# A change to a kernel

A Trainium2 kernel in raw Bass. Each change is traced through the code before it is run; then its result is given, and at the end why.

## The inputs

From the reference program:

~~~python
kernel_name = 'mk_adj_resnorm_d2_adj_r2_095f83'
~~~

The reference program's inputs, by name, type and shape:

~~~text
x: float32 [32, 256, 128]
adj: float32 [256, 256]
L0_gnn_W1: float32 [128, 128]
L0_gnn_b1: float32 [128]
L0_gnn_W2: float32 [128, 128]
L0_gnn_b2: float32 [128]
L1_gnn_Wg0: float32 [128, 128]
L1_gnn_bg0: float32 [128]
L1_gnn_Wg1: float32 [128, 128]
L1_gnn_bg1: float32 [128]
L1_gnn_Wih: float32 [4, 512, 128]
L1_gnn_Whh: float32 [4, 512, 128]
L1_gnn_bih: float32 [4, 512]
L1_gnn_bhh: float32 [4, 512]
~~~

## The kernel

This version passes the check below. Parts that the changes do not touch are left out, as marked.

~~~python
from contextlib import ExitStack
import concourse.bass as bass
from concourse import mybir
ALU = mybir.AluOpType
ACT = mybir.ActivationFunctionType
F32 = mybir.dt.float32
AX_X = mybir.AxisListType.X
P = 128
T = 2
N = T * P
LN_EPS = 1e-5
TINY = 1e-30
POINTS = 7
ROUNDS = 6
BIG = 1e38
FLOOR = 1e-37
DEFLATE = 8.0 * 2.0 ** -24
class Chain:
    def __init__(self, engine, sem, base=0):
        self.engine, self.sem, self.base, self.n = engine, sem, base, 0
    def post(self, ins):
        self.n += 1
        ins.then_inc(self.sem, 1)
    def wait(self, n):
        self.engine.wait_ge(self.sem, self.base + n)
    def __call__(self, ins):
        self.n += 1
        ins.then_inc(self.sem, 1)
        self.engine.wait_ge(self.sem, self.base + self.n)
def spectral_lstm_kernel(nc, x, adj, W1, b1, W2, b2, Wg0, bg0, Wg1, bg1, Wih, Whh, bih, bhh, out):
    B = x.shape[0]
    with ExitStack() as ctx:
        def sb(name, shape, dt=F32):
            return ctx.enter_context(nc.sbuf_tensor(name, shape, dt))
        def sem(name):
            return ctx.enter_context(nc.semaphore(name))
        banks = [ctx.enter_context(nc.psum_tensor(f"bank{i}", [P, 512], F32)) for i in range(8)]
        GR = 4
        H = P // 2
# ... lines 40 to 44 left out
        A = sb("A", [P, T, N + 1])
        I_vec = sb("I_vec", [P, T, N + 1])
        I_ = I_vec[:, :, 0:N]
# ... lines 48 to 52 left out
        QT = sb("QT", [P, T, N])
# ... lines 54 to 56 left out
        U = sb("U", [P, T, N])
        UT = sb("UT", [P, T, N])
        S = sb("S", [P, T, N])
# ... lines 60 to 70 left out
        NB = sb("NB", [P, N])
        junk = sb("junk", [P, T, N])
        Aa = sb("Aa", [P, T])
        VP = [sb(f"VP{i}", [P, 4, T]) for i in range(2)]
# ... lines 75 to 84 left out
        F = GR * POINTS
        GRID = H * F
# ... lines 87 to 112 left out
        Z = sb("Z", [P, T, N])
        ZT = sb("ZT", [P, T, N])
# ... lines 115 to 124 left out
        D = P
        C = B // 8
        CHUNKS = B // C
        CW = C * D
        xs = sb("xs", [P, T, B * D])
        G = sb("G", [P, T, B * D])
# ... lines 131 to 140 left out
        WT = [sb("WihT", [P, 16, P]), sb("WhhT", [P, 16, P])]
# ... lines 142 to 152 left out
        MV = sb("MV", [P, T, B, 2])
# ... lines 154 to 157 left out
        def tiles(flat):
            return flat.rearrange("p (t n) -> p t n", t=T)
        def sequences(flat):
            return flat.rearrange("p (c n) -> p c n", c=C)
# ... lines 162 to 178 left out
        JOBS = []
# ... lines 180 to 187 left out
        NJ = len(JOBS)
        GATES = [3 if s_ == 0 else 4 for _, s_, _, _, _ in JOBS]
        NG = sum(GATES)
        PAIRS = CHUNKS // 2
        def jobs_before(i, k, s):
            return i * 2 * NJ + 2 * k + s
        def acts_before(i, k, s):
            return i * 2 * NG + 2 * sum(GATES[:k]) + s * GATES[k]
        def prods_before(i, k, s):
            later = [2 if step else 0 for _, step, _, _, _ in JOBS]
            return i * 2 * sum(later) + 2 * sum(later[:k]) + s * later[k]
        def shaped(flat, shape):
            n = 1
            for k in shape:
                n *= k
            return flat[:, 0:n] if len(shape) == 1 else flat[:, 0:n].rearrange("p (c w) -> p c w", c=shape[0])
# ... lines 204 to 230 left out
        p_ready = sem("p_ready")
# ... lines 232 to 245 left out
        v_kept = sem("v_kept")
        cols_ready = sem("cols_ready")
        (lead_ready, sign_ready, signed_ready, nb_ready, h_ready, rh_ready, minus_ready, k_ready, g_ready,
         s2_ready, half_done) = [
# ... lines 250 to 274 left out
        PHASES = [(k, k + N // 8, k) for k in range(0, N, N // 8)]
        def qtmp_before(j, t0):
            return j * 2 if t0 == 0 else j + P
        MS_FIRST = 2 * (P - 1) + 10
        MS_LINKS = MS_FIRST + 3
        QC = P // 4
        def pivots_done(i):
            return 2 + 2 * i
        W_LOADS = 8
        CONSTS = 8 + POINTS
# ... lines 285 to 309 left out
        def _(pool):
# ... lines 311 to 343 left out
            for j0, j1, c0 in PHASES:
                t0 = c0 // P
                with pool.Fori(j0, j1) as j:
                    for t in range(t0, T):
                        pool.wait_ge(qtmp_ready, 1 + qtmp_before(j, t0) + t - t0 + 1)
                        nc.gpsimd.tensor_tensor(QT[:, t, :], QT[:, t, :], qtmp[:, t, :],
                                                ALU.add).then_inc(QT_done, 1)
# ... lines 351 to 372 left out
        def _(act):
# ... lines 374 to 383 left out
            for j0, j1, c0 in PHASES:
                t0 = c0 // P
                with act.Fori(j0 // 2, j1 // 2) as half_j:
                    for odd in range(2):
# ... lines 388 to 392 left out
                        for src, dst in ((A, col_A), (I_vec, col_I), (below, col_below)):
                            ins = nc.scalar.activation(dst[:, t0:T], src[:, t0:T, bass.ds(j + 1, 1)].squeeze(2),
                                                       ACT.Copy)
                        ins.then_inc(cols_ready, 1)
                        act.wait_ge(nrv_ready, n)
                        act.wait_ge(qrow_ready, act.snap(half_j * 2 + (odd + 2)))
                        act.wait_ge(QT_done, qtmp_before(j, t0) + 1)
                        for t in range(t0, T):
                            nc.scalar.activation(qtmp[:, t, :], banks[5][:, 0:N], ACT.Copy,
                                                 scale=parts_of[1 - odd][:, 0, t:t + 1]).then_inc(qtmp_ready, 1)
# ... lines 403 to 468 left out
        def _(pe):
# ... lines 470 to 483 left out
            for k in range(8):
# ... lines 485 to 490 left out
                ins.then_inc(wT_ready, 1)
            def over_rows(out_ap, lhs, rhs, t0):
                for t in range(t0, T):
                    ins = nc.tensor.matmul(out_ap, lhs(t), rhs(t), start=(t == t0), stop=(t == T - 1))
                return ins
            pe.wait_ge(deg_ready, 1)
# ... lines 497 to 503 left out
            for j0, j1, c0 in PHASES:
                t0, w = c0 // P, N - c0
                with pe.Fori(j0 // 2, j1 // 2) as half_j:
                    for odd in range(2):
# ... lines 508 to 510 left out
                        over_rows(banks[odd][:, 0:w + 1], lambda t: I_vec[:, t, N:N + 1].to_broadcast([P, P]),
                                  lambda t: I_vec[:, t, c0:N + 1], t0).then_inc(arow_ready, 1)
                        pe.wait_ge(v_kept, n)
                        pe.wait_ge(QT_done, qtmp_before(j, t0) + 1)
                        over_rows(banks[5][:, 0:N], lambda t: VP[1 - odd][:, 0, t:t + 1].to_broadcast([P, P]),
                                  lambda t: QT[:, t, :], t0).then_inc(qrow_ready, 1)
                        pe.wait_ge(p_ready, n)
                        over_rows(banks[2][:, 0:w + 1], lambda t: VP[odd][:, 1, t:t + 1].to_broadcast([P, P]),
                                  lambda t: I_vec[:, t, c0:N + 1], t0).then_inc(prow_ready, 1)
            pe.wait_ge(diag_ready, 1)
            for t in range(T):
# ... lines 522 to 525 left out
            with pe.Fori(0, CHUNKS) as c:
                for t in range(T):
                    pe.wait_ge(xst_ready, c * T + t + 1)
                    for b in range(C):
                        ins = nc.tensor.transpose(banks[1 + t][:, b * P:(b + 1) * P], xst[:, t, b * P:(b + 1) * P],
                                                  ident[:])
                    ins.then_inc(xT_ready, 1)
                for t in range(T):
                    pe.wait_ge(xT_saved, c * T + t + 1)
                    if t == 0:
                        pe.wait_ge(G_saved, 1 + c * T)
                    for b in range(C):
                        ins = nc.tensor.matmul(banks[3 + t][:, b * P:(b + 1) * P], xT[:, t, b * P:(b + 1) * P],
                                               W1s[:], start=True, stop=True)
                    ins.then_inc(G_ready, 1)
            pe.wait_ge(G_saved, 1 + CHUNKS * T)
            def search_products(n):
                pe.wait_ge(last_ready, n)
                nc.tensor.matmul(banks[6][:, 0:F], swap[:], last[:], start=True, stop=True).then_inc(partner_ready, 1)
                pe.wait_ge(count_ready, n)
                nc.tensor.matmul(banks[7][:, 0:F], pair[:], cnt[:], start=True, stop=True).then_inc(total_ready, 1)
            search_products(1)
            pe.wait_ge(spread_ready, 1)
            for k in range(4):
                nc.tensor.matmul(banks[k][:, 0:GRID // 4], ones[:],
                                 spread_cnt[:, k * (H // 4):(k + 1) * (H // 4), :].rearrange("p h f -> p (h f)"),
                                 start=True, stop=True).then_inc(allcnt_ready, 1)
            with pe.Fori(0, ROUNDS - 1) as r:
                search_products(pe.snap(r + 2))
            pe.wait_ge(q_ready, 1)
            for k in range(2):
                nc.tensor.matmul(banks[6 + k][:, :], swap[:], q4[:, k * 512:(k + 1) * 512], start=True,
                                 stop=True).then_inc(qswap_ready, 1)
            pe.wait_ge(amax_ready, 2)
            nc.tensor.matmul(banks[0][:, 0:2], ones[:], pv[:, 0:2], start=True, stop=True).then_inc(alam_ready, 1)
            pe.wait_ge(Z_ready, T)
            for t in range(T):
                for s in range(T):
                    ins = nc.tensor.transpose(banks[t][:, s * P:(s + 1) * P], Z[:, s, t * P:(t + 1) * P], ident[:])
                ins.then_inc(ZT_ready, 1)
            pe.wait_ge(ZT_saved, 2)
            def square(bank, lhsT, rhs):
                for m in range(T):
                    for k in range(T):
                        ins = nc.tensor.matmul(banks[bank][:, m * N:(m + 1) * N], lhsT[:, k, m * P:(m + 1) * P],
                                               rhs[:, k, :], start=(k == 0), stop=(k == T - 1))
                return ins
            square(2, QT, ZT).then_inc(Uraw_ready, 1)
            square(3, ZT, QT).then_inc(Uraw_ready, 1)
            pe.wait_ge(Uraw_saved, 2)
            square(4, U, U).then_inc(gram_ready, 1)
            pe.wait_ge(gram_saved, 1)
            square(5, UT, Xp).then_inc(U_ready, 1)
            square(6, Xp, UT).then_inc(U_ready, 1)
            pe.wait_ge(U_saved, 2)
            with pe.Fori(0, PAIRS) as i:
                pe.wait_ge(aggb_ready, 1 + i * (2 * T))
                for s in range(2):
                    for m in range(T):
                        for k in range(T):
                            ins = nc.tensor.matmul(banks[4 * s + m][:, :], U[:, k, m * P:(m + 1) * P],
                                                   G[:, k, bass.ds(i * (2 * CW) + s * CW, CW)], start=(k == 0),
                                                   stop=(k == T - 1))
                        ins.then_inc(agg_ready, 1)
                pe.wait_ge(y_used, 1 + i * (2 * T))
                for s in range(2):
                    pe.wait_ge(relu_ready, (i * 2 + s + 1) * T)
                    for b in range(C):
                        o = banks[4 * s + 2 + b // 2][:, b % 2 * N:(b % 2 + 1) * N]
                        for k in range(T):
                            ins = nc.tensor.matmul(o, rls[s][:, k, b * P:(b + 1) * P], UT[:, k, :], start=(k == 0),
                                                   stop=(k == T - 1))
                        if b % 2:
                            ins.then_inc(ur_ready, 1)
                for s in range(2):
                    pe.wait_ge(ur_saved, (i * 2 + s + 1) * T)
                    for t in range(T):
                        for b in range(C):
                            ins = nc.tensor.matmul(banks[4 * s + 2 + t][:, b * P:(b + 1) * P],
                                                   urTs[s][:, b, t * P:(t + 1) * P], W2s[:], start=True, stop=True)
                        ins.then_inc(y_ready, 1)
            def gate_products(k, s, which, rhs, start, stop):
                wd, step, _, _, shape = JOBS[k]
                for g_ in (0, 2, 1, 3):
                    if g_ == 1 and step == 0:
                        continue
                    ins = nc.tensor.matmul(shaped(banks[4 * s + g_][:, :], shape),
                                           WT[which][:, 4 * (wd - 1) + g_, :], rhs, start=start, stop=stop)
                return ins
            def times_adj(src, s, done):
                for b in range(C):
                    o = banks[4 * s + 2 + b // 2][:, b % 2 * N:(b % 2 + 1) * N]
                    for k in range(T):
                        ins = nc.tensor.matmul(o, src[:, k, b * P:(b + 1) * P], adjT[:, k, :], start=(k == 0),
                                               stop=(k == T - 1))
                    if b % 2:
                        ins.then_inc(done, 1)
            with pe.Fori(0, PAIRS) as i:
                for s in range(2):
                    pe.wait_ge(x1s_ready, (i * 2 + s + 1) * T)
                    times_adj(x1c[s], s, ax_ready)
                for s in range(2):
                    pe.wait_ge(ax_saved, (i * 2 + s + 1) * T)
                    pe.wait_ge(x2_ready, 1 + i * (2 * T))
                    for t in range(T):
                        for b in range(C):
                            ins = nc.tensor.matmul(banks[4 * s + t][:, b * P:(b + 1) * P],
                                                   axT[s][:, b, t * P:(t + 1) * P], Wg0s[:], start=True, stop=True)
                        ins.then_inc(h1_ready, 1)
                for s in range(2):
                    pe.wait_ge(h1_saved, (i * 2 + s + 1) * T)
                    times_adj(h1[s], s, ah_ready)
                for s in range(2):
                    pe.wait_ge(ah_saved, (i * 2 + s + 1) * T)
                    for t in range(T):
                        nc.tensor.matmul(banks[4 * s + t][:, :], Wg1s[:],
                                         ahT[s][:, 2 * t:2 * t + 2, :].rearrange("p c n -> p (c n)"),
                                         start=True, stop=True).then_inc(h2_ready, 1)
                for k, (wd, step, seq, _, shape) in enumerate(JOBS):
                    for s in range(2):
                        if k == 0:
                            pe.wait_ge(h2_saved, (i * 2 + s + 1) * T)
                        else:
                            pe.wait_ge(act_done, acts_before(i, k - 1, s) + GATES[k - 1])
                        if k >= 2 and step == 0:
                            pe.wait_ge(hid_ready, jobs_before(i, k - 1, s) + 1)
                        ins = gate_products(k, s, 0, seq(hc[s]), True, step == 0)
                        if step > 0:
                            pe.wait_ge(hid_ready, jobs_before(i, k - 1, s) + 1)
                            ins = gate_products(k, s, 1, shaped(hid[s], shape), False, True)
                        ins.then_inc(gates_ready, 1)
                for s in range(2):
                    pe.wait_ge(hid_ready, jobs_before(i, NJ - 1, s) + 1)
                    for t in range(T):
                        for b in range(C):
                            ins = nc.tensor.transpose(banks[4 * s + t][:, b * P:(b + 1) * P],
                                                      hc[s][:, b, t * P:(t + 1) * P], ident[:])
                        ins.then_inc(hT_ready, 1)
        @block.vector
        def _(dve):
            V = nc.vector
            link = Chain(dve, dve_link)
            dve.wait_ge(consts, CONSTS)
            dve.wait_ge(loaded_adj, 16)
            for t in range(T):
                dve.wait_ge(adjT_ready, t + 1)
                V.tensor_copy(adjT[:, t, :], banks[t][:, 0:N]).then_inc(adjT_saved, 1)
            dve.wait_ge(adjT_saved, T)
            link(V.tensor_tensor(S[:], adj_sb[:], adjT[:], ALU.add))
            V.tensor_scalar(S[:], S[:], 0.5, None, ALU.mult).then_inc(S_ready, 1)
            dve.wait_ge(S_ready, 1)
            V.tensor_tensor(msk[:], S[:], I_, ALU.mult).then_inc(S_ready, 1)
            dve.wait_ge(colsum_ready, 1)
            link(V.tensor_copy(rowD[:], banks[3][:, 0:N]))
            link(V.scalar_tensor_tensor(out=rowA[:], in0=banks[2][:, 0:N], scalar=2.0, in1=rowD[:],
                                        op0=ALU.mult, op1=ALU.subtract))
            V.tensor_scalar(rowB[:], rowA[:], TINY, None, ALU.max).then_inc(deg_ready, 1)
            dve.wait_ge(gw_loaded, 64)
            V.tensor_tensor(bstage[:, 0, :], bstage[:, 0, :], bstage[:, 1, :], ALU.add).then_inc(bias_ready, 1)
            dve.wait_ge(degroot_ready, 1)
            link(V.reciprocal(rowD[:], rowC[:]))
            link(V.tensor_tensor(rowD[:], rowD[:], rowB[:], ALU.mult))
            link(V.tensor_tensor(rowC[:], rowC[:], rowD[:], ALU.add))
            link(V.tensor_scalar(rowC[:], rowC[:], 0.5, None, ALU.mult))
            link(V.reciprocal(rowD[:], rowC[:]))
            link(V.tensor_scalar(rowB[:], rowA[:], 0.0, None, ALU.is_gt))
            link(V.tensor_tensor(rowD[:], rowD[:], rowB[:], ALU.mult))
            for t in range(T):
                link(V.tensor_tensor(wk[:, t, :], I_[:, t, :], rowD[:], ALU.mult))
                link(V.tensor_reduce(dinv_col[:, t:t + 1], wk[:, t, :], AX_X, ALU.add))
                link(V.tensor_tensor(wk[:, t, :], I_[:, t, :], rowA[:], ALU.mult))
                link(V.tensor_tensor(wk[:, t, :], wk[:, t, :], S[:, t, :], ALU.subtract))
                link(V.scalar_tensor_tensor(out=A[:, t, 0:N], in0=wk[:, t, :], scalar=dinv_col[:, t:t + 1],
                                            in1=rowD[:], op0=ALU.mult, op1=ALU.mult))
            link(V.tensor_reduce(sm[:, 0:1], below[:, 0, 0:N], AX_X, ALU.add))
            link(V.tensor_scalar(sm[:, 1:2], lower_half[:], -1.0, float(H), ALU.add, ALU.mult))
            for g in range(GR):
                link(V.tensor_scalar(eigidx[:, g:g + 1], sm[:, 0:1], sm[:, 1:2], float(g * H), ALU.add, ALU.add))
            link(V.memset(A[:, :, N:N + 1], 0.0))
            V.tensor_tensor(vec_col, A[:, :, 0], below[:, :, 0], ALU.mult).then_inc(a_ready, 1)
            for j0, j1, c0 in PHASES:
                t0, w = c0 // P, N - c0
                ts = slice(t0, T)
                with dve.Fori(j0 // 2, j1 // 2) as half_j:
                    for odd in range(2):
                        j = half_j * 2 + odd
                        n, n1 = dve.snap(j + 1), dve.snap(j + 2)
                        arow = banks[odd]
                        prow = banks[2]
                        lead = bass.ds(j + 1 - c0, 1)
                        parts, vp = parts_of[odd], VP[odd]
                        a_lead, nb, v_lead = leads[:, 0:1], leads[:, 1:2], leads[:, 2:3]
                        dve.wait_ge(arow_ready, n)
                        V.tensor_scalar(sigma, arow[:, w:w + 1], TINY, None, ALU.max).then_inc(sigma_ready, 1)
                        V.tensor_scalar(a_lead, arow[:, lead], 1.0, None, ALU.mult).then_inc(lead_ready, 1)
                        dve.wait_ge(A_done, n)
                        def times_column(t):
                            V.tensor_tensor_reduce(out=junk[:, t, 0:w], in0=A[:, t, c0:N], in1=arow[:, 0:w],
                                                   scale=1.0, scalar=0.0, op0=ALU.mult, op1=ALU.add,
                                                   accum_out=Aa[:, t:t + 1])
                        times_column(t0)
                        dve.wait_ge(qrow_ready, n)
                        dve.wait_ge(qtmp_ready, 1 + qtmp_before(j, t0))
                        dve.wait_ge(lead_ready, n)
                        V.tensor_scalar(sgh[:], a_lead, 0.0, -0.5, ALU.is_ge, ALU.add).then_inc(sign_ready, 1)
                        dve.wait_ge(root_ready, n)
                        V.reciprocal(sm[:, 0:1], root)
                        dve.wait_ge(sign_ready, n)
                        V.tensor_tensor(signed_sr[:], sr[:], sgh[:].to_broadcast([P, 2]), ALU.mult).then_inc(signed_ready, 1)
                        if t0 == 0:
                            times_column(1)
                        dve.wait_ge(cols_ready, n)
                        dve.wait_ge(signed_ready, n)
                        V.scalar_tensor_tensor(out=nb, in0=sm[:, 0:1], scalar=signed_sr[:, 0:1],
                                               in1=signed_sr[:, 1:2], op0=ALU.mult, op1=ALU.add).then_inc(nb_ready, 1)
                        V.tensor_scalar(minus_flag[:], sigma, TINY, -1.0, ALU.is_gt, ALU.mult)
                        dve.wait_ge(nb_ready, n)
                        V.scalar_tensor_tensor(out=vec_col[:, ts], in0=col_I[:, ts], scalar=nb, in1=vec_col[:, ts],
                                               op0=ALU.mult, op1=ALU.add).then_inc(v_ready, 1)
                        V.scalar_tensor_tensor(out=vp[:, 1, ts], in0=col_A[:, ts], scalar=nb, in1=Aa[:, ts],
                                               op0=ALU.mult, op1=ALU.add).then_inc(p_ready, 1)
                        V.scalar_tensor_tensor(out=sm[:, 2:3], in0=a_lead, scalar=nb, in1=sigma,
                                               op0=ALU.mult, op1=ALU.add).then_inc(h_ready, 1)
                        dve.wait_ge(v_ready, n)
                        V.tensor_scalar(vp[:, 0, ts], vec_col[:, ts], 1.0, None, ALU.mult).then_inc(v_kept, 1)
                        dve.wait_ge(h_ready, n)
                        V.reciprocal(sm[:, 3:4], sm[:, 2:3]).then_inc(rh_ready, 1)
                        V.tensor_tensor(v_lead, a_lead, nb, ALU.add)
                        dve.wait_ge(v_kept, n1)
                        V.tensor_tensor(vp[:, 2:4, ts], vp[:, 0:2, ts],
                                        col_below[:, ts].unsqueeze(1).to_broadcast([P, 2, T - t0]), ALU.mult)
                        dve.wait_ge(rh_ready, n)
                        V.tensor_tensor(sm[:, 4:5], sm[:, 3:4], minus_flag[:], ALU.mult).then_inc(minus_ready, 1)
                        V.tensor_tensor(base_col[:, ts], col_A[:, ts], col_below[:, ts], ALU.mult)
                        minus_rh = sm[:, 4:5]
                        dve.wait_ge(minus_ready, n)
                        V.tensor_tensor(sm[:, 6:7], v_lead, minus_rh, ALU.mult)
                        V.tensor_tensor(parts[:, :, ts], vp[:, :, ts], minus_rh.unsqueeze(2).to_broadcast([P, 4, T - t0]),
                                        ALU.mult).then_inc(nrv_ready, 1)
                        dve.wait_ge(nrv_ready, n1)
                        V.scalar_tensor_tensor(out=base_col[:, ts], in0=parts[:, 3, ts], scalar=v_lead,
                                               in1=base_col[:, ts], op0=ALU.mult, op1=ALU.add)
                        V.tensor_scalar(arow[:, lead], v_lead, 1.0, None, ALU.mult)
                        dve.wait_ge(prow_ready, n)
                        V.tensor_scalar(sm[:, 7:8], prow[:, w:w + 1], sm[:, 6:7], prow[:, lead], ALU.mult,
                                        ALU.add).then_inc(k_ready, 1)
                        V.tensor_tensor(sm[:, 5:6], prow[:, w:w + 1], minus_rh, ALU.mult).then_inc(g_ready, 1)
                        dve.wait_ge(k_ready, n)
                        V.scalar_tensor_tensor(out=vec_col[:, ts], in0=parts[:, 2, ts], scalar=sm[:, 7:8],
                                               in1=base_col[:, ts], op0=ALU.mult, op1=ALU.add).then_inc(a_ready, 1)
                        for t in range(t0, T):
                            ins = V.scalar_tensor_tensor(out=A[:, t, c0:N], in0=prow[:, 0:w],
                                                         scalar=parts[:, 0, t:t + 1], in1=A[:, t, c0:N],
                                                         op0=ALU.mult, op1=ALU.add)
                            if t == t0:
                                dve.wait_ge(g_ready, n)
                                V.scalar_tensor_tensor(out=s2[:, ts], in0=parts[:, 0, ts], scalar=sm[:, 5:6],
                                                       in1=parts[:, 1, ts], op0=ALU.mult,
                                                       op1=ALU.add).then_inc(s2_ready, 1)
                        ins.then_inc(half_done, 1)
                        V.tensor_scalar(NB[:, bass.ds(j, 1)], nb, 1.0, None, ALU.mult)
                        dve.wait_ge(s2_ready, n)
                        for t in range(t0, T):
                            if t > t0:
                                dve.wait_ge(half_done, n)
                            ins = V.scalar_tensor_tensor(out=A[:, t, c0:N], in0=arow[:, 0:w],
                                                         scalar=s2[:, t:t + 1], in1=A[:, t, c0:N],
                                                         op0=ALU.mult, op1=ALU.add)
                        ins.then_inc(A_done, 1)
            dve.wait_ge(A_done, 1 + N)
            V.tensor_tensor(msk[:], A[:, :, 0:N], I_, ALU.mult).then_inc(diag_ready, 1)
            link(V.memset(NB[:, N - 1:N], 0.0))
            link(V.memset(e2s[:, 0:1], 0.0))
            link(V.tensor_tensor(e2s[:, 1:N], NB[:, 0:N - 1], NB[:, 0:N - 1], ALU.mult))
            link(V.tensor_scalar(e2s[:], e2s[:], FLOOR, -1.0, ALU.max, ALU.mult))
            link(V.tensor_scalar(e_row[:], NB[:], -1.0, None, ALU.mult))
            dve.wait_ge(drow_ready, 1)
            dve.wait_ge(wT_saved, 8)
            link(V.tensor_copy(d_row[:], banks[0][:, 0:N]))
            link(V.tensor_tensor(rowB[:], e_row[:], NB[:], ALU.max))
            link(V.tensor_reduce(sm[:, 0:1], d_row[:], AX_X, ALU.max))
            link(V.tensor_reduce(sm[:, 1:2], rowB[:], AX_X, ALU.max))
            link(V.tensor_reduce(sm[:, 2:3], d_row[:], AX_X, ALU.min))
            link(V.tensor_scalar(sm[:, 3:4], sm[:, 1:2], 2.002, sm[:, 0:1], ALU.mult, ALU.add))
            link(V.tensor_scalar(sm[:, 4:5], sm[:, 1:2], -2.002, sm[:, 2:3], ALU.mult, ALU.add))
            link(V.tensor_tensor(width[:], sm[:, 3:4], sm[:, 4:5], ALU.subtract))
            link(V.tensor_tensor(sm[:, 5:6], width[:], sm[:, 3:4], ALU.max))
            link(V.tensor_scalar(sm[:, 6:7], sm[:, 4:5], -1.0, None, ALU.mult))
            link(V.tensor_tensor(sm[:, 5:6], sm[:, 5:6], sm[:, 6:7], ALU.max))
            link(V.scalar_tensor_tensor(out=sm[:, 4:5], in0=sm[:, 5:6], scalar=-1e-5, in1=sm[:, 4:5],
                                        op0=ALU.mult, op1=ALU.add))
            link(V.scalar_tensor_tensor(out=width[:], in0=sm[:, 5:6], scalar=2e-5, in1=width[:],
                                        op0=ALU.mult, op1=ALU.add))
            for g in range(GR):
                link(V.tensor_scalar(lo[:, g:g + 1], sm[:, 4:5], 1.0, None, ALU.mult))
            link(V.tensor_tensor_scan(out=steps_row[:], data0=ones[:, 0:F], data1=ones[:, 0:F], initial=0.0,
                                      op0=ALU.add, op1=ALU.bypass))
            link(V.tensor_scalar(sm[:, 0:1], eigidx[:, 0:1], float(F), None, ALU.mult))
            link(V.tensor_scalar(steps_row[:], steps_row[:], sm[:, 0:1], 1.0 / (GRID + 1), ALU.add, ALU.mult))
            link(V.memset(dd[:, 0:1], 0.0))
            link(V.memset(e2d[:, 0:1], 0.0))
            link(V.tensor_copy(dd[0:H, :], d_row[0:H, :]))
            link(V.tensor_copy(dd[H:P, :], d_row[H:P, ::-1]))
            link(V.tensor_copy(e2d[0:H, 1:N], e2s[0:H, 1:N]))
            link(V.tensor_copy(e2d[H:P, 1:N], e2s[H:P, N - 1:0:-1]))
            V.tensor_scalar(pts[:], steps_row[:], width[:, 0:1], lo[:, 0:1], ALU.mult, ALU.add).then_inc(pts_ready, 1)
            def pivots(chain, steps, shifted, pivot, width_, quarter=None):
                for i in range(1, steps):
                    if quarter and i % QC == 0:
                        quarter(i // QC)
                    chain(V.reciprocal(inv[:, 0:width_], pivot(i - 1)))
                    chain(V.scalar_tensor_tensor(out=pivot(i), in0=inv[:, 0:width_], scalar=e2d[:, i:i + 1],
                                                 in1=shifted(i), op0=ALU.mult, op1=ALU.add))
            def count_below(ms, n, cells):
                dve.wait_ge(pts_ready, n)
                ms(V.tensor_tensor(dx[:, 0:QC, :], dd[:, 0:QC].unsqueeze(2).to_broadcast([P, QC, F]),
                                   pts[:].unsqueeze(1).to_broadcast([P, QC, F]), ALU.subtract))
                ms(V.tensor_copy(q[:, 0, :], dx[:, 0, :]))
                pivots(ms, P, lambda i: dx[:, i, :], lambda i: q[:, i, :], F,
                       lambda c: dve.wait_ge(dx_ready, 3 * (n - 1) + c))
                V.tensor_scalar(last[:], q[:, P - 1, :], -BIG, BIG, ALU.max, ALU.min).then_inc(last_ready, 1)
                dve.wait_ge(last_ready, n)
                ms.post(V.tensor_scalar(q[:, 3 * QC:P, :], q[:, 3 * QC:P, :], 0.0, None, ALU.is_lt))
                ms.post(V.tensor_scalar(gneg[:], last[:], 0.0, None, ALU.is_lt))
                ms.wait(ms.n - 1)
                dve.wait_ge(negative_ready, n)
                ms(V.tensor_reduce(cnt[:], q[:, 2 * QC:P, :].rearrange("p n f -> p f n"), AX_X, ALU.add))
                dve.wait_ge(partner_ready, n)
                ms(V.reciprocal(inv[:], banks[6][:, 0:F]))
                ms(V.scalar_tensor_tensor(out=inv[:], in0=inv[:], scalar=e2s[:, P:P + 1], in1=last[:],
                                          op0=ALU.mult, op1=ALU.add))
                ms(V.tensor_scalar(inv[:], inv[:], 0.0, None, ALU.is_lt))
                ms(V.tensor_tensor(inv[:], inv[:], gneg[:], ALU.subtract))
                V.scalar_tensor_tensor(out=cnt[:], in0=inv[:], scalar=lower_half[:, 0:1], in1=cnt[:],
                                       op0=ALU.mult, op1=ALU.add).then_inc(count_ready, 1)
                ms(V.tensor_scalar(width[:], width[:], 1.0 / cells, None, ALU.mult))
                dve.wait_ge(total_ready, n)
            def step_up(ms):
                ms(V.scalar_tensor_tensor(out=lo[:], in0=moved[:], scalar=width[:, 0:1], in1=lo[:],
                                          op0=ALU.mult, op1=ALU.add))
            ms = Chain(dve, ms_link)
            count_below(ms, 1, GRID + 1)
            assert ms.n == MS_FIRST, ms.n
            V.tensor_tensor(spread_cnt[:], banks[7][:, 0:F].unsqueeze(1).to_broadcast([P, H, F]),
                            ident[:, 0:H].unsqueeze(2).to_broadcast([P, H, F]), ALU.mult).then_inc(spread_ready, 1)
            for k in range(4):
                dve.wait_ge(allcnt_ready, k + 1)
                for g in range(GR):
                    link(V.tensor_scalar(dx_flat[:, 0:GRID // 4], banks[k][:, 0:GRID // 4], eigidx[:, g:g + 1],
                                         0.0, ALU.is_le, ALU.add, accum_out=below_e[:, g, k:k + 1]))
            link(V.tensor_reduce(moved[:], below_e[:], AX_X, ALU.add))
            step_up(link)
            with dve.Fori(0, ROUNDS - 1) as r:
                ms = Chain(dve, ms_link, MS_FIRST + r * MS_LINKS)
                V.scalar_tensor_tensor(out=pts[:].rearrange("p (g f) -> p g f", g=GR),
                                       in0=frac[:].unsqueeze(1).to_broadcast([P, GR, POINTS]),
                                       scalar=width[:, 0:1], in1=lo[:].unsqueeze(2).to_broadcast([P, GR, POINTS]),
                                       op0=ALU.mult, op1=ALU.add).then_inc(pts_ready, 1)
                count_below(ms, dve.snap(r + 2), POINTS + 1)
                ms(V.tensor_tensor(inv[:].rearrange("p (g f) -> p g f", g=GR),
                                   banks[7][:, 0:F].rearrange("p (g f) -> p g f", g=GR),
                                   eigidx[:].unsqueeze(2).to_broadcast([P, GR, POINTS]), ALU.is_le))
                ms(V.tensor_reduce(moved[:], inv[:].rearrange("p (g f) -> p g f", g=GR), AX_X, ALU.add))
                step_up(ms)
                assert ms.n == MS_LINKS, ms.n
            link(V.tensor_scalar(width[:], width[:], 0.5, None, ALU.mult))
            link(V.tensor_scalar(lamg[:], lo[:], width[:, 0:1], None, ALU.add))
            link(V.tensor_copy(lam[0:H, :], lamg[0:H, 0:T]))
            link(V.tensor_copy(lam[H:P, :], lamg[H:P, T:GR]))
            V.tensor_tensor(pv[:, 0:1], lam[:, 0:1], I_[:, 0, 0:1], ALU.mult).then_inc(amax_ready, 1)
            V.tensor_tensor(pv[:, 1:2], lam[:, 1:2], I_[:, 1, N - 1:N], ALU.mult).then_inc(amax_ready, 1)
            link(V.tensor_tensor(dx4.rearrange("p (n g) -> p n g", g=GR), dd[:].unsqueeze(2).to_broadcast([P, N, GR]),
                                 lamg[:].unsqueeze(1).to_broadcast([P, N, GR]), ALU.subtract))
            link(V.tensor_copy(q4[:, 0:GR], dx4[:, 0:GR]))
            tw = Chain(dve, tw_link)
            pivots(tw, N, lambda i: dx4[:, i * GR:(i + 1) * GR], lambda i: q4[:, i * GR:(i + 1) * GR], GR)
            V.tensor_scalar(q4, q4, -BIG, BIG, ALU.max, ALU.min).then_inc(q_ready, 1)
            dve.wait_ge(q_ready, 1)
            own = q4.rearrange("p (n g) -> p g n", g=GR)
            tw(V.tensor_copy(top[0:H], own[0:H, 0:T, :]))
            tw(V.tensor_copy(bottom[H:P], own[H:P, T:GR, ::-1]))
            dve.wait_ge(qswap_ready, 2)
            for k in range(2):
                other = banks[6 + k][:, :].rearrange("p (n g) -> p g n", g=GR)
                tw(V.tensor_copy(bottom[0:H, :, N - (k + 1) * P:N - k * P], other[0:H, 0:T, ::-1]))
                tw(V.tensor_copy(top[H:P, :, k * P:(k + 1) * P], other[H:P, T:GR, :]))
            vec = Chain(dve, vec_link)
            for t in range(T):
                down, up = top[:, t, :], bottom[:, t, :]
                vec(V.tensor_tensor(gam[:, t, :], down, up, ALU.add))
                vec(V.tensor_scalar(wk[:, t, :], d_row[:], lam[:, t:t + 1], None, ALU.subtract))
                vec(V.tensor_tensor(gam[:, t, :], gam[:, t, :], wk[:, t, :], ALU.subtract))
                vec(V.scalar_tensor_tensor(out=gam[:, t, :], in0=gam[:, t, :], scalar=-1.0, in1=gam[:, t, :],
                                           op0=ALU.mult, op1=ALU.max))
                vec(V.tensor_reduce(moved[:, t:t + 1], gam[:, t, :], AX_X, ALU.min))
                vec(V.tensor_scalar(msk[:, t, :], gam[:, t, :], moved[:, t:t + 1], None, ALU.is_le))
                vec(V.tensor_tensor_scan(out=wk[:, t, :], data0=msk[:, t, :], data1=msk[:, t, :], initial=0.0,
                                         op0=ALU.add, op1=ALU.bypass))
                vec(V.tensor_scalar(wk[:, t, :], wk[:, t, :], 1.0, None, ALU.is_equal))
                vec(V.tensor_tensor(msk[:, t, :], msk[:, t, :], wk[:, t, :], ALU.mult))
                vec(V.reciprocal(rF[:, t, :], down))
                vec(V.tensor_tensor(rF[:, t, :], rF[:, t, :], NB[:], ALU.mult))
                vec(V.reciprocal(rB[:, t, :], up))
                vec(V.memset(rB[:, t, 0:1], 0.0))
                vec(V.tensor_tensor(rB[:, t, 1:N], rB[:, t, 1:N], NB[:, 0:N - 1], ALU.mult))
                for r_ in (rF, rB):
                    vec(V.tensor_scalar(r_[:, t, :], r_[:, t, :], -3e38, 3e38, ALU.max, ALU.min))
                vec(V.tensor_tensor_scan(out=wk[:, t, ::-1], data0=rF[:, t, ::-1], data1=msk[:, t, ::-1],
                                         initial=0.0, op0=ALU.mult, op1=ALU.add))
                vec(V.tensor_tensor_scan(out=Z[:, t, :], data0=rB[:, t, :], data1=msk[:, t, :],
                                         initial=0.0, op0=ALU.mult, op1=ALU.add))
                vec(V.tensor_tensor(Z[:, t, :], Z[:, t, :], wk[:, t, :], ALU.add))
                vec(V.tensor_tensor(Z[:, t, :], Z[:, t, :], msk[:, t, :], ALU.subtract))
                vec(V.tensor_tensor(wk[:, t, :], Z[:, t, :], Z[:, t, :], ALU.mult))
                ins = V.tensor_reduce(nsq[:, t:t + 1], wk[:, t, :], AX_X, ALU.add)
                if t < T - 1:
# ... lines 942 to 953 left out
            K = N // 16 - 1
# ... lines 955 to 962 left out
            def spread(row):
                return row.unsqueeze(1).to_broadcast([P, T, K])
            def every16(first):
                return slice(first, first + 16 * (K - 1) + 1, 16)
# ... lines 967 to 1048 left out
            def over_batches(tile):
                return tile.unsqueeze(1).to_broadcast([P, C, D])
            STATS = 2 * T * C + T + 1
# ... lines 1052 to 1138 left out
_INS = ['x', 'adj', 'L0_gnn_W1', 'L0_gnn_b1', 'L0_gnn_W2', 'L0_gnn_b2', 'L1_gnn_Wg0', 'L1_gnn_bg0', 'L1_gnn_Wg1',
        'L1_gnn_bg1', 'L1_gnn_Wih', 'L1_gnn_Whh', 'L1_gnn_bih', 'L1_gnn_bhh']
def kernel(**inputs):
# ... lines 1142 to 1147 left out
    for name in _INS:
        a = _np.ascontiguousarray(inputs[name])
        arrays[f"in_{name}_dram"] = a
        args.append(nc.dram_tensor(f"in_{name}_dram", a.shape, _mybir.dt.from_np(a.dtype), kind="ExternalInput").ap())
    args.append(nc.dram_tensor("out_0_dram", inputs['x'].shape, F32, kind="ExternalOutput").ap())
# ... lines 1153 to 1156 left out
~~~

## The check

Each version is built for the chip and then run in the instruction-level simulator with its race detector on. The run must end, and the outputs must be finite and agree with the reference within bounds. A version can fail by a data race, a semaphore race, a deadlock, NaN or inf, wrong values, a read of memory that it has not written, or a refusal by the build. The simulator fills memory that was never written with NaN and refuses most reads of bytes that still belong to an earlier tile.

## Change 1, to the kernel above

~~~diff
--- before.py
+++ after.py
@@ -723,7 +723,8 @@
                             V.tensor_tensor_reduce(out=junk[:, t, 0:w], in0=A[:, t, c0:N], in1=arow[:, 0:w],
                                                    scale=1.0, scalar=0.0, op0=ALU.mult, op1=ALU.add,
                                                    accum_out=Aa[:, t:t + 1])
-                        times_column(t0)
+                        if t0 == 0:
+                            times_column(0)
                         dve.wait_ge(qrow_ready, n)
                         dve.wait_ge(qtmp_ready, 1 + qtmp_before(j, t0))
                         dve.wait_ge(lead_ready, n)
@@ -732,12 +733,11 @@
                         V.reciprocal(sm[:, 0:1], root)
                         dve.wait_ge(sign_ready, n)
                         V.tensor_tensor(signed_sr[:], sr[:], sgh[:].to_broadcast([P, 2]), ALU.mult).then_inc(signed_ready, 1)
-                        if t0 == 0:
-                            times_column(1)
-                        dve.wait_ge(cols_ready, n)
+                        times_column(1)
                         dve.wait_ge(signed_ready, n)
                         V.scalar_tensor_tensor(out=nb, in0=sm[:, 0:1], scalar=signed_sr[:, 0:1],
                                                in1=signed_sr[:, 1:2], op0=ALU.mult, op1=ALU.add).then_inc(nb_ready, 1)
+                        dve.wait_ge(cols_ready, n)
                         V.tensor_scalar(minus_flag[:], sigma, TINY, -1.0, ALU.is_gt, ALU.mult)
                         dve.wait_ge(nb_ready, n)
                         V.scalar_tensor_tensor(out=vec_col[:, ts], in0=col_I[:, ts], scalar=nb, in1=vec_col[:, ts],
~~~

### Trace

1. The diff, in order.
- Hunk 1: the early unconditional `times_column(t0)` becomes `if t0 == 0: times_column(0)`. It touches `junk`, `A`, `arow` (bank `odd`) and `Aa`.
- Hunk 2a: `if t0 == 0: times_column(1)` becomes unconditional, still after `signed_sr`.
- Hunk 2b: `dve.wait_ge(cols_ready, n)` moves from before the `nb` instruction to after it, ahead of `minus_flag`. No increment changes.

2. Coverage of the tiles. PHASES has eight entries of width 32, with c0 = 0, 32, 64, 96 (t0 = 0) and 128, 160, 192, 224 (t0 = 1).
- For j = 0, c0 = 0, w = 256: column 0 early and column 1 late, exactly as before.
- For j = 128, c0 = 128, w = 128: the old code ran `times_column(1)` early; the new code runs it once, late.
- For j = 255, c0 = 224, w = 32: again once, on `A[:, 1, 224:256]`.
`Aa[:, 0:1]` is not written when t0 = 1, but the reader takes `Aa[:, ts]` with ts = 1:2. No product is missing or doubled.

3. Is `A` ready at the late product? `dve.wait_ge(A_done, n)` still stands before both positions. At j = 128 it waits for 129. The final update of the preceding trip carries `ins.then_inc(A_done, 1)`, and `A` is next written far below, after `k_ready`. The values read are the same.

4. Is `arow` still intact? `arow_ready` at n orders PE's write before it. PE's next row goes to `banks[1 - odd]`, and PE returns to bank `odd` two trips later. The DVE write `V.tensor_scalar(arow[:, lead], v_lead, ...)` follows `nrv_ready`, later in the trip. PE meanwhile writes banks 5 and 2, and ACT's printed product reads bank 5. The final reader of `arow` in the trip, the update scaled by `s2`, is much later than the moved read, so PE's permission to reuse the bank is not tightened by it.

5. Can `Aa` be stale at `vp[:, 1, ts]`? The product carries no increment. In the new t0 = 1 order the DVE issues: product, wait `signed_ready`, `nb` with `.then_inc(nb_ready, 1)`, wait `cols_ready`, `minus_flag`, wait `nb_ready`, `vec_col`, then the `vp` read. VectorE is strict FIFO by the Trainium skill's PSUM page, but its VectorE page warns that a same-engine read after write is not made safe by the pipeline drain, and that a semaphore or one intervening DVE instruction removes the staleness. Here the `nb_ready` wait is met by an instruction behind the product in that FIFO, and three DVE instructions lie between. This distance equals the one the t0 = 0 phases have always used, so the accumulator value is settled before its read.

6. With the early product gone for t0 = 1, do neighbours lose a spacer? `a_lead` is read by `sgh` behind `lead_ready`. `root` is read behind `root_ready`. `sgh` is read behind `sign_ready`. `sm[:, 0:1]` from the reciprocal is read by `nb` behind `signed_ready`, whose increment sits on the later `signed_sr` instruction. Each dependency keeps its own wait.

7. What did `cols_ready` guard between its old and new places? Only the `nb` instruction. Its operands are `sm[:, 0:1]`, `signed_sr` and output `leads[:, 1:2]`; ACT's column copies write `col_A`, `col_I`, `col_below` and read `A`, `I_vec`, `below`. These sets are disjoint. Some ACT lines in this loop are left out, so another reader of `nb` there is not assumed.

8. Are all column readers still behind the wait? `col_I` is first read in the `vec_col` instruction, `col_A` in `vp`, `col_below` in `vp[:, 2:4]`; all follow. The overwrite of `vec_col` matters too: at j = 255 ACT reads column j + 1 = 256, which is `vec_col` itself. The DVE write of `vec_col` still follows `cols_ready` at 256, so that read is finished.

9. Could the moved wait hang or race? ACT's printed increment is one per trip, and the threshold stays n. The DVE only performs more work before the wait, so no producer can be starved by it. `nb_ready` is incremented and waited once per trip by the DVE as before. The early DVE waits on `qrow_ready` and `qtmp_ready` no longer have a product ahead of them for t0 = 1, but neither depends on that product.

10. Operand forms are unchanged: `times_column(1)` uses the same SBUF and PSUM operands with one PSUM tensor input. There is no new allocation.

11. Weighing: the riskiest access is the late `Aa[:, 1:2]` write against the `vp` read, closed by `dve.wait_ge(nb_ready, n)` on an instruction queued behind the product. The moved `cols_ready` wait still precedes each read of the copied columns. The arithmetic is identical, so the version is expected to pass.

Verdict before the run: it passes the check (chance of passing: 95 in 100).

### Result

The version passed the check.

## Why change 1 passed

A near version failed with a data race:

~~~text
RaceCondition: Single-core race (core 0)
READ(Aa) without proper synchronization with prior op WRITE(Aa) which is DVE instruction #4265, but this READ is only synchronized with DVE instructions through #4264.
Prior Instruction I-2862 : DVE TENSOR_TENSOR_REDUCE out=[dt.float32@junk_set+256:[[512, 128], [1, 128]], dt.float32@Aa_set+1:[[2, 128], [1, 1]]] in=[dt.float32@A_set+385:[[514, 128], [1, 128]], dt.float32@bank0_set:[[512, 128], [1, 128]], 0, 1] isa_opcode=174 verify=True op_name=TENSOR_TENSOR_REDUCE rd1_en=True subdim=0 shape=CustomDveShape.TTSS imm2=0.0 row=1 perf_max=0 stateful=False 
[cut]
~~~

From that version to this one:

~~~diff
--- before.py
+++ after.py
@@ -734,11 +734,8 @@
                         dve.wait_ge(sign_ready, n)
                         V.tensor_tensor(signed_sr[:], sr[:], sgh[:].to_broadcast([P, 2]), ALU.mult).then_inc(signed_ready, 1)
-                        if t0 == 0:
-                            times_column(1)
+                        times_column(1)
                         dve.wait_ge(signed_ready, n)
                         V.scalar_tensor_tensor(out=nb, in0=sm[:, 0:1], scalar=signed_sr[:, 0:1],
                                                in1=signed_sr[:, 1:2], op0=ALU.mult, op1=ALU.add).then_inc(nb_ready, 1)
-                        if t0 == 1:
-                            times_column(1)
                         dve.wait_ge(cols_ready, n)
                         V.tensor_scalar(minus_flag[:], sigma, TINY, -1.0, ALU.is_gt, ALU.mult)
~~~

The easiest break is `Aa[:, 1:2]`. `times_column(1)` carries no increment, and `scalar=nb, in1=Aa[:, ts]` later reads its accumulator on the same engine. The product now stands ahead of the instruction that ends in `.then_inc(nb_ready, 1)`, so `dve.wait_ge(nb_ready, n)` before the reader covers it too.

The near version issued the t0 = 1 product just behind that increment. Its message shows the pair: the write is DVE instruction #4265, and the read is synchronized only through #4264, likely the `nb` instruction. `A_set+385` is row 1, column 128 (257 + 128), and the count is 128, so this is the c0 = 128 phase; `bank0_set` gives even j.

The deciding rule comes from the message: a wait covers DVE instructions up to the one whose increment meets it, and none queued later. The Trainium skill's VectorE page likewise says the drain alone does not make a same-engine read after write safe.

The moved `dve.wait_ge(cols_ready, n)` skips only the `nb` instruction, which reads `sm[:, 0:1]` and `signed_sr`. The `col_I`, `col_A` and `col_below` reads all stay behind it.

The trace in hindsight. The forecast was right. Step 5 decided it: the `nb_ready` increment sits on an instruction behind the product. Its count of three DVE instructions between product and reader is correct (`nb`, `minus_flag`, `vec_col`), but the count is not what satisfies the checker. The near version still had two between them and failed. The VectorE page reports that one intervening instruction removed the staleness in its measurements, so the checker is stricter there; the near version on a chip is not run.

Step 8 takes `vec_col` to be column 256 of `I_vec`, whose definition is left out. Step 7 sets aside left-out ACT lines; the pass settles that doubt for the simulator alone.

To carry over. When a DVE instruction without its own increment is moved, check that it still precedes the instruction whose increment the reader's wait counts; intervening instructions alone did not satisfy the race detector here.
